# A change to a kernel

A Trainium2 kernel in Tile for eight cores. Each change is traced through the code before it is run; then its result is given, and at the end why.

## The inputs

From the reference program:

~~~python
kernel_name = 'mk_sandwich_d1_jaxref_r8_60c4e7'
~~~

The reference program's inputs, by name, type and shape, before any split over the cores:

~~~text
L0_attn_x: bfloat16 [2, 1024, 128]
L0_attn_Wq: bfloat16 [128, 1024]
L0_attn_Wk: bfloat16 [128, 1024]
L0_attn_Wv: bfloat16 [128, 1024]
L0_attn_Wo: bfloat16 [1024, 128]
L0_attn_bo: bfloat16 [128]
L0_attn_rel_pos_bias: bfloat16 [16, 128]
L0_ffn_Wfc_s: bfloat16 [128, 512]
L0_ffn_bfc_s: bfloat16 [512]
L0_ffn_Wproj_s: bfloat16 [512, 128]
L0_ffn_bproj_s: bfloat16 [128]
L0_ffn_Wr: bfloat16 [128, 8]
L0_ffn_Wfc: bfloat16 [8, 128, 512]
L0_ffn_bfc: bfloat16 [8, 512]
L0_ffn_Wproj: bfloat16 [8, 512, 128]
L0_ffn_bproj: bfloat16 [8, 128]
~~~

## The kernel

This version passes the check below.

~~~python
import functools
import numpy as np
import concourse.bass as bass
from concourse import mybir
from concourse.bass_isa import ReduceOp
ACT = mybir.ActivationFunctionType
ALU = mybir.AluOpType
F32, F16, BF16, U32, I32, U8 = mybir.dt.float32, mybir.dt.float16, mybir.dt.bfloat16, mybir.dt.uint32, mybir.dt.int32, mybir.dt.uint8
CORES = ("core_a", "core_b", "hbm")
GROUPS = [list(range(8))]
EPS = 1e-5
TRACE_MAX = 730.0
TRACE_PER_BIAS = 1200.0 / 64
def input_shard_spec():
    return {
        "L0_attn_Wq": (None, CORES),
        "L0_attn_Wk": (None, CORES),
        "L0_attn_Wv": (None, CORES),
        "L0_attn_rel_pos_bias": (CORES, None),
    }
def segments(par):
    def seg(j, off=0):
        c0 = (j + 1 - par) // 2
        return (j, c0, off)
    if par == 0:
        return [[seg(0)], [seg(2), seg(6, 384)], [seg(1), seg(5, 384)], [seg(3), seg(4, 256)]]
    return [[seg(0)], [seg(2), seg(6, 384)], [seg(1)], [seg(3), seg(7, 384)], [seg(4), seg(5, 256)]]
ORDER = [segments(0), segments(1)]
PAIRS = [[0, 1], [2, 3], [4, 5], [6, 8], [7]]
POOL_EM = {(0, 0), (0, 1), (1, 0), (1, 1), (1, 2)}
ACT_EV = {("q", 2)}
SPLIT_EV = set()
BRANCH = ("ex", 0, 0, 1)
LAST, HALVES = (1, 1, 4), [slice(0, 1), slice(1, 2)]
POOL_PP = (4, 5, 6, 8, 7)
SLOTS = {"S": 2, "m": 4}
FILL = 0.8
MM = 0.000513
def av_parts(par, b):
    k = len(ORDER[par])
    if (par, b) == (1, 1):
        return [((0, 1), 0, 4), ((2, 3), 0, 3), ((2, 3), 3, 4), ((2, 3), 4, 5)]
    return [((0, 1), 0, k), ((2,), 0, k), ((3,), 0, k)]
def graph():
    g = {}
    def add(key, eng, dur, deps, alloc=None, uses=(), row=False):
        g[key] = (eng, dur, list(deps), alloc, list(uses), row)
    for key, t in (("QK0", 8.15), ("xT0", 7.0), ("xTa", 9.55), ("E", 8.0), ("Wo", 17.5), ("Wf0", 13.0), ("Wf1", 16.0), ("Wp", 21.5)):
        add((key,), "X", t, [])
    add(("pj", "v", 0), "PE", 0.28, [("xT0",)], "m")
    add(("ev", "v", 0), "DVE", 0.6, [("pj", "v", 0)], None, [("pj", "v", 0)])
    for n, gr in [("k", 1), ("q", 2), ("k", 2), ("v", 1), ("k", 3), ("q", 1), ("v", 2), ("v", 3), ("q", 3)]:
        add(("pj", n, gr), "PE", 0.28, [("xTa",)], "m")
        act = (n, gr) in ACT_EV
        if (n, gr) in SPLIT_EV:
            add(("eh", n, gr), "ACT", 0.265, [("pj", n, gr)], None, [("pj", n, gr)])
            add(("ev", n, gr), "DVE", 0.331, [("pj", n, gr)], None, [("pj", n, gr)])
            continue
        add(("ev", n, gr), "ACT" if act else "DVE", 0.48 if act else 0.6, [("pj", n, gr)], None, [("pj", n, gr)])
    src = lambda n, gr: ([("QK0",)] if gr == 0 else [("ev", n, gr)]) + ([("eh", n, gr)] if (n, gr) in SPLIT_EV else [])
    prev = None
    for par in range(2):
        for b in range(2):
            for bi, bank in enumerate(ORDER[par]):
                js = [j for (j, _, _) in bank]
                deps = [d for j in js for d in src("k", 2 * b + j % 2)] + src("q", 2 * b + par) + ([prev] if prev else [])
                cols = sum((4 - c0) * 128 for (_, c0, _) in bank)
                q, e, m = ("qk", par, b, bi), ("ex", par, b, bi), ("em", par, b, bi)
                add(q, "PE", cols * MM, deps, "S", (), True)
                add(e, "ACT", 0.955 if (par, b, bi) == LAST else 0.905, [q], None, [q])
                single = len(bank) == 1
                pool = (par, bi) in POOL_EM
                add(m, "Pool" if pool else "DVE", (0.625 if single else 1.105) if pool else (0.21 if (par, b, bi) == LAST else 0.335),
                    [e, ("E",)])
                prev = q
            first = {}
            for k, (cs, b0, b1) in enumerate(av_parts(par, b)):
                need, cnt, vg = [], 0, set()
                for bi in range(b0, b1):
                    for (j, _, _) in ORDER[par][bi]:
                        c = sum(j <= 2 * c_ + par for c_ in cs)
                        if c:
                            cnt += 2 * c
                            need.append(("em", par, b, bi))
                            vg.add(("ev", "v", 2 * b + j % 2))
                a = ("av", par, b, k)
                cp = cs[0] // 2
                if cp not in first:
                    first[cp] = [a]
                    add(a, "PE", cnt * 0.034, need + list(vg), "m")
                else:
                    add(a, "PE", cnt * 0.034, need + list(vg) + [first[cp][-1]], None, [first[cp][0]])
                    first[cp].append(a)
            for cp in range(2):
                add(("nr", par, b, cp), "DVE", 0.56, [first[cp][-1]], None, [first[cp][0]])
                add(("ot", par, b, cp), "PE", 0.14, [("nr", par, b, cp)], "m")
                add(("oc", par, b, cp), "DVE", 0.335, [("ot", par, b, cp)], None, [("ot", par, b, cp)])
        add(("sd", par), "Pool", 0.12, [("oc", par, b, cp) for b in range(2) for cp in range(2)])
        add(("ld", par), "X", 2.2, [("sd", par)])
    for e in range(10):
        pool = e in POOL_PP
        dur = 0.1 if e == 9 else (1.105 if pool else 0.335)
        add(("pp", e), "Pool" if pool else "DVE", dur, [("Wf0" if e in (0, 1, 2, 3) else "Wf1",)])
    last = None
    for u in range(2):
        K = lambda n: (n, u)
        add(K("wo"), "PE", 0.62, [("ld", u), ("Wo",)], "m")
        add(K("s1"), "DVE", 0.62, [K("wo")], None, [K("wo")])
        add(K("p1"), "Pool", 0.505, [K("s1")])
        add(K("cv"), "DVE", 0.26, [K("wo")], None, [K("wo")])
        add(K("v2"), "DVE", 0.265, [K("cv"), K("p1")])
        add(K("p2"), "Pool", 0.505, [K("v2")])
        add(K("xi"), "DVE", 0.33, [K("s1"), K("p1")], None, [K("wo")])
        add(K("xn"), "DVE", 0.2, [K("xi"), K("p2")])
        add(K("x1"), "Pool", 0.55, [K("xi")])
        add(K("tp"), "PE", 0.07, [K("xn")], "m")
        add(K("xT"), "DVE", 0.135, [K("tp")], None, [K("tp")])
        add(K("rm"), "PE", 0.03, [K("xT"), ("pp", 9)], "m")
        add(K("rt"), "DVE", 0.36, [K("rm")], None, [K("rm")])
        add(K("rd"), "Pool", 0.35, [K("rt")])
        add(K("rg"), "ACT", 0.1, [K("rd")])
        add(K("ga"), "Pool", 1.0, [K("rg")])
        add(K("gt"), "PE", 0.07, [K("ga")], "m")
        add(K("gc"), "DVE", 0.135, [K("gt")], None, [K("gt")])
        for pr, es in enumerate(PAIRS):
            n = len(es)
            add(("up", u, pr), "PE", 0.225 * n, [K("xT")] + [("pp", e) for e in es] + ([("up", u, pr - 1)] if pr else []), "S")
            dur = 0.051 + 0.427 * n + (1.28 if u == 0 and pr == 0 else 0)
            deps = [("up", u, pr)] + ([("ex", 1, 1, 4)] if u == 0 else [])
            add(("ge", u, pr), "ACT", dur, deps, None, [("up", u, pr)])
            add(("dn", u, pr), "PE", 0.225 * n + (0.07 if 8 in es else 0), [("ge", u, pr), ("Wp",)] + ([K("gc")] if 8 in es else []), "m")
            add(("ac", u, pr), "DVE", 0.27 * n + (0.33 if pr == 3 else 0), [("dn", u, pr), K("ga")] + ([("ac", u, pr - 1)] if pr else []), None, [("dn", u, pr)])
        add(K("s3"), "DVE", 0.62, [("ac", u, 4)])
        add(K("p3"), "Pool", 0.505, [K("s3")])
        add(K("c3"), "DVE", 0.2, [K("s3")])
        add(K("z"), "DVE", 0.26, [K("c3"), K("p3"), K("x1")])
        add(K("so"), "Pool", 0.12, [K("z")])
        add(K("go"), "X", 2.2, [K("so")])
        add(K("do"), "X", 3.2, [K("go")])
    return g
BONUS = {}
EPS_T = 0.1
LAT = {("DVE", "DVE"): 0.125, ("PE", "PE"): 0.0, ("ACT", "ACT"): 0.0, ("Pool", "Pool"): 0.1}
def bonus(key):
    k = key[0]
    if k in ("av", "nr", "ot", "oc", "em") and key[1] == 0 or k == "sd" and key[1] == 0:
        return BON_A
    if k in ("wo", "s1", "p1", "cv", "v2", "xi", "p2", "xn", "tp", "xT", "rm", "rt", "rg", "ga", "gt", "gc", "up", "ge", "dn", "ac") and key[1] == 0:
        return BON_H
    return 0.0
BON_A, BON_H = 5.0, 0.0
def plan(start):
    g = graph()
    lat = lambda a, b: 0.0 if "X" in (a, b) else LAT.get((a, b), 0.19)
    succ = {k: [] for k in g}
    users = {k: [] for k in g}
    for k, (_, _, deps, _, uses, _) in g.items():
        for d in deps:
            succ[d].append(k)
        for t in uses:
            users[t].append(k)
    prio = {}
    def tail(k):
        if k not in prio:
            prio[k] = g[k][1] + max([tail(s) + lat(g[k][0], g[s][0]) for s in succ[k]], default=0.0)
        return prio[k]
    for k in g:
        tail(k)
    prio = {k: v + bonus(k) for k, v in prio.items()}
    free = dict(start)
    end, beg, order, slot = {}, {}, [], {}
    opened = {"S": [], "m": []}
    rowmode = False
    todo = list(g)
    while todo:
        cand = []
        for k in todo:
            eng, dur, deps, alloc, uses, row = g[k]
            if any(d not in end for d in deps):
                continue
            t = max([end[d] + lat(g[d][0], eng) for d in deps], default=0.0)
            if alloc:
                o = opened[alloc]
                if len(o) >= SLOTS[alloc]:
                    old = o[-SLOTS[alloc]]
                    if any(x not in end for x in users[old]):
                        continue
                    slot[k] = max([0.0] + [end[x] + 0.19 for x in users[old]])
                    t = max(t, slot[k])
            if eng != "X":
                t = max(t, free[eng])
                if eng == "PE" and row != rowmode:
                    t += 0.1
            cand.append((t, k))
        assert cand, todo
        t0 = min(c[0] for c in cand)
        e0 = {g[k][0] for t, k in cand if t <= t0 + 1e-9}
        pick = max(((prio[k], -t, k) for t, k in cand if g[k][0] in e0 and t <= t0 + (EPS_T if g[k][0] != "X" else 0)), key=lambda z: z[:2])
        k = pick[2]
        t = -pick[1]
        eng, dur, deps, alloc, uses, row = g[k]
        beg[k], end[k] = t, t + dur
        if eng != "X":
            free[eng] = t + dur
        if eng == "PE":
            rowmode = row
        if alloc:
            opened[alloc].append(k)
        order.append(k)
        todo.remove(k)
        if k == BRANCH:
            for e_ in free:
                free[e_] += 0.46
    return order, beg, end, g, slot
START = {"PE": 7.9, "ACT": 8.15, "DVE": 8.52, "Pool": 8.0}
def kernel(tc, ins, outs):
    nc = tc.nc
    x = ins["L0_attn_x"][:, :, :].rearrange("b t d -> (b t) d")
    out = outs[0][:, :, :].rearrange("b t d -> (b t) d")
    cst = np.zeros((128, 136), dtype=np.float16)
    cst[:, 0:128] = np.eye(128)
    cst[:, 128:136] = np.arange(8)
    cst_d = nc.inline_tensor(cst, name="cst_c")
    toep = nc.dram_tensor("toep", [2, 128, 384], F16)
    items = []
    H = {}
    def at(t, fn, *a):
        items.append((t, len(items), fn, a))
    with tc.sbuf_pool(name="sb", bufs=1) as sb, tc.sbuf_pool(name="wk", bufs=6) as wk, \
            tc.psum_pool(name="psS", bufs=2) as psS, tc.psum_pool(name="psM", bufs=4) as psM:
        T = lambda shape, dt, name: sb.tile(shape, dt, name=name)
        X0 = T([128, 4, 128], BF16, "X0")
        xq = T([128, 2, 128], BF16, "xq")
        W = {n: T([128, 128], BF16, "W" + n) for n in "qkv"}
        cs = T([128, 136], F16, "cs")
        eye = cs[:, 0:128]
        iota = T([128, 8], F32, "iota")
        rel = T([2, 128], BF16, "rel")
        Wo = T([128, 8, 128], BF16, "Wo")
        bo = T([1, 128], BF16, "bo")
        Wfr = T([128, 4616], BF16, "Wfr")
        Wfb = T([128, 4616], BF16, "Wfb")
        Wfc = T([128, 4616], F16, "Wfc")
        bpr = T([9, 128], BF16, "bpr")
        Wps = T([128, 4, 128], BF16, "Wps")
        Wpe = T([128, 8, 4, 128], BF16, "Wpe")
        Wf = lambda e: Wfc[:, e * 512:(e + 1) * 512]
        Wp = lambda e: Wps[:, :, :] if e == 8 else Wpe[:, e, :, :]
        ones = T([1, 128], BF16, "ones")
        gf = T([2, 384], F16, "gf")
        nb = T([2, 1], F32, "nb")
        E = T([128, 2, 256], F16, "E")
        dsrc = T([128, 256], F16, "dsrc")
        junk = T([128, 1], F32, "junk")
        QT = [T([128, 4, 128], F16, f"QT{g}") for g in range(4)]
        KT = [T([128, 4, 128], F16, f"KT{g}") for g in range(4)]
        V1 = [T([128, 4, 2, 65], F16, f"V{g}") for g in range(4)]
        xT0 = T([128, 4, 128], F16, "xT0")
        xTo = T([128, 2, 128], F16, "xTo")
        xTa = T([128, 8, 2, 128], F16, "xTa")
        recv = [T([128, 8, 128], F16, f"recv{p}") for p in range(2)]
        send = [T([128, 8, 128], F16, f"send{p}") for p in range(2)]
        gath = [T([64, 8, 2, 128], BF16, f"gath{p}") for p in range(2)]
        osend = [T([128, 128], BF16, f"osend{p}") for p in range(2)]
        Wfc_d, Wfs_d, Wr_d = ins["L0_ffn_Wfc"], ins["L0_ffn_Wfc_s"], ins["L0_ffn_Wr"]
        def wf_part(e0, e1):
            nc.sync.dma_start(out=Wfr[1:128, e0 * 512:e1 * 512].rearrange("p (e h) -> p e h", e=e1 - e0),
                              in_=Wfc_d[e0:e1, 1:128, :].rearrange("e d h -> d e h"))
        def wf_row(e0, e1):
            nc.sync.dma_start(out=Wfb[1:128, e0 * 512:e1 * 512].rearrange("p (e h) -> p e h", e=e1 - e0),
                              in_=Wfc_d[e0:e1, 0:1, :].rearrange("e d h -> d e h").to_broadcast([127, e1 - e0, 512]))
        def loads_a():
            nc.scalar.dma_start(out=X0[:], in_=x[0:1024, :].rearrange("(i q p) d -> q p i d", q=2, p=128)[0])
            pid = nc.sync.partition_id()
            nc.sync.dma_start(out=xq[:], in_=x[bass.ds(pid * 256, 256), :].rearrange("(u p) d -> p u d", p=128))
            nc.scalar.dma_start(out=rel[:], in_=ins["L0_attn_rel_pos_bias"][:, :])
            nc.sync.dma_start(out=W["v"][:], in_=ins["L0_attn_Wv"][:, :])
            nc.scalar.activation(junk[:], dsrc[:, 0:1], ACT.Exp)
            nc.scalar.dma_start(out=W["q"][:], in_=ins["L0_attn_Wq"][:, :])
            nc.scalar.dma_start(out=W["k"][:], in_=ins["L0_attn_Wk"][:, :])
            nc.scalar.dma_start(out=cs[:], in_=cst_d[:, :])
            wf_part(0, 2)
        def hold():
            nc.vector.memset(Wfb[:, 0:1], 0.0)
        def loads_c():
            q = nc.sync
            wf_row(0, 4)
            q.dma_start(out=Wfr[0:1, 0:4096], in_=ins["L0_ffn_bfc"][:, :].rearrange("(o e) h -> o (e h)", o=1))
            q.dma_start(out=Wfr[0:1, 4096:4608], in_=ins["L0_ffn_bfc_s"][:].rearrange("(o h) -> o h", o=1))
            q.dma_start(out=Wfr[1:128, 4608:4616], in_=Wr_d[1:128, :])
            q.dma_start(out=Wfb[1:128, 4608:4616], in_=Wr_d[0:1, :].to_broadcast([127, 8]))
            wf_part(2, 8)
            wf_row(4, 8)
            q.dma_start(out=Wfr[1:128, 4096:4608], in_=Wfs_d[1:128, :])
            q.dma_start(out=Wfb[1:128, 4096:4608], in_=Wfs_d[0:1, :].to_broadcast([127, 512]))
            q.dma_start(out=Wo[:], in_=ins["L0_attn_Wo"][:, :].rearrange("(r p) d -> p r d", p=128))
            q.dma_start(out=bo[:], in_=ins["L0_attn_bo"][:].rearrange("(o d) -> o d", o=1))
            q.dma_start(out=bpr[0:8, :], in_=ins["L0_ffn_bproj"][:, :])
            q.dma_start(out=bpr[8:9, :], in_=ins["L0_ffn_bproj_s"][:].rearrange("(o d) -> o d", o=1))
            q.dma_start(out=Wpe[:], in_=ins["L0_ffn_Wproj"][:, :, :].rearrange("e (p c) d -> p e c d", c=4))
            q.dma_start(out=Wps[:], in_=ins["L0_ffn_Wproj_s"][:, :].rearrange("(p c) d -> p c d", c=4))
        def prep(eng, lo, hi):
            eng.tensor_tensor(Wfc[:, lo:hi], Wfr[:, lo:hi], Wfb[:, lo:hi], ALU.subtract)
        mh = T([128, 8], F32, "mh")
        xn2 = [T([128, 128], F16, f"xn2{u}") for u in range(2)]
        mask = T([128, 256], U8, "mask")
        hind = T([128, 2], F32, "hind")
        chk = T([1, 1], I32, "chk")
        def setup():
            nc.vector.memset(dsrc[:], 0.25)
            nc.gpsimd.memset(gf[:, 0:127], 0.0)
            nc.gpsimd.memset(gf[:, 255:384], 1.0)
            nc.gpsimd.memset(mh[:], -0.5)
            nc.gpsimd.memset(hind[:], 0.0)
            nc.gpsimd.memset(hind[0:64, 0:1], 1.0)
            nc.gpsimd.memset(hind[64:128, 1:2], 1.0)
            for u in range(2):
                nc.gpsimd.memset(xn2[u][:, 0:1], 1.0)
            nc.gpsimd.memset(ones[:], 1.0)
            for g in range(4):
                nc.gpsimd.memset(V1[g][:, :, :, 64:65], 1.0)
            nc.vector.memset(Wfb[0:1], 0.0)
            nc.vector.memset(Wfr[0:1, 4608:4616], 0.0)
        def toeplitz_w():
            nc.vector.tensor_scalar(nb[:], rel[:, 0:1], -1.0 / 64, None, ALU.mult)
            nc.scalar.activation(gf[:, 127:255], rel[:, ::-1], ACT.Exp, bias=nb[:], scale=1.0 / 64)
            nc.sync.dma_start(out=toep[:, :, :], in_=gf[:].unsqueeze(1).to_broadcast([2, 128, 384]))
            tap = bass.AP(tensor=toep, offset=127, ap=[[383, 128], [128 * 384, 2], [1, 256]])
            nc.sync.dma_start(out=E[:, :, :], in_=tap)
        at(0.0, setup)
        at(0.1, loads_a)
        at(2.3, toeplitz_w)
        def dummy(n, cols=256):
            d = psM.tile([128, 512], F32, name="dum", tag="m")
            for _ in range(n):
                nc.tensor.matmul(d[:, 0:cols], dsrc[:, 0:128], dsrc[:, 0:cols], start=True, stop=True)
        st = T([128, 6, 6], F32, "st")
        mv = T([128, 6, 2], F32, "mv")
        ve = T([128, 6], F32, "ve")
        rs = T([128, 6], F32, "rs")
        nm = T([128, 6], F32, "nm")
        xn0 = T([128, 6, 128], F16, "xn0")
        blk = lambda i: X0[:, i, :] if i < 4 else xq[:, i - 4, :]
        def ln1_stats(lo, hi):
            for i in range(lo, hi):
                nc.vector.bn_stats(st[:, i, :], blk(i))
            for i in range(lo, hi):
                nc.vector.bn_aggr(mv[:, i, :], st[:, i, :])
            nc.vector.tensor_scalar(ve[:, lo:hi], mv[:, lo:hi, 1], EPS, None, ALU.add)
            nc.gpsimd.tensor_tensor(rs[:, lo:hi], ve[:, lo:hi], mh[:, lo:hi], ALU.pow)
        xc = T([128, 2, 128], F32, "xc")
        def ln1_nm(lo, hi):
            nc.vector.scalar_tensor_tensor(nm[:, lo:hi], mv[:, lo:hi, 0], -1.0, rs[:, lo:hi], ALU.mult, ALU.mult)
        def ln1_norm(lo, hi, act=False):
            for i in range(lo, hi):
                if act:
                    nc.scalar.activation(xn0[:, i, :], blk(i), ACT.Identity, bias=nm[:, i:i + 1], scale=rs[:, i:i + 1])
                else:
                    nc.vector.tensor_scalar(xn0[:, i, :], blk(i), mv[:, i, 0:1], rs[:, i:i + 1], ALU.subtract, ALU.mult)
        tps = {}
        def ln1_t(lo, hi):
            k = lo // 4
            if k not in tps:
                tps[k] = psM.tile([128, 4, 128], F16, name=f"tp1{k}", tag="m")
            for i in range(lo, hi):
                nc.tensor.transpose(tps[k][:, i - 4 * k, :], xn0[:, i, :], eye)
        def ln1_c(k):
            if k:
                nc.vector.tensor_copy(xTo[:], tps[k][:, 0:2, :])
            else:
                nc.scalar.activation(xT0[:], tps[k][:], ACT.Copy)
        def own():
            nc.vector.tensor_copy(iota[:], cs[:, 128:136])
            for u in range(2):
                nc.vector.tensor_scalar(xc[:, u, :], xq[:, u, :], mv[:, 4 + u, 0:1], None, ALU.subtract)
        gaps = {}
        cur = [None]
        def fill(region):
            n = max(0.0, gaps.get(cur[0], 0.0) - 0.25) / 0.131 * (0.5 if (cur[0] or "-")[0] == "wo" else FILL)
            w = min(256, region.shape[-1])
            for _ in range(int(n * 256 / w)):
                nc.tensor.matmul(region[:, 0:w], dsrc[:, 0:128], dsrc[:, 0:w], start=True, stop=True)
        def emit(key):
            cur[0] = key
            run[key[0]](*key[1:])
        def xsrc(g, i):
            if g == 0:
                return xT0[:, i, :]
            b, par = g // 2, g % 2
            return xTa[:, 4 * b + i, par, :]
        def xall(g):
            if g == 0:
                return xT0[:, :, :]
            b, par = g // 2, g % 2
            return xTa[:, 4 * b:4 * b + 4, par, :]
        ps = {}
        def psum(key, shape, dt, tag):
            pool = psS if tag == "S" else psM
            ps[key] = pool.tile(shape, dt, name="p" + key[0], tag=tag)
            return ps[key]
        def pj(n, g):
            p = psum(("pj", n, g), [128, 4, 128], F32, "m")
            fill(p[:].rearrange("p a b -> p (a b)"))
            if n == "v":
                for i in range(4):
                    nc.tensor.matmul(p[:, i, :], xsrc(g, i), W["v"][:], start=True, stop=True)
            else:
                nc.tensor.matmul(p[:], W[n][:], xall(g), start=True, stop=True)
        def ev(n, g, act=None):
            p = ps["pj", n, g]
            if n == "v":
                src, dst = p[:].rearrange("p i (h e) -> p i h e", h=2), V1[g][:, :, :, 0:64]
            elif (n, g) in SPLIT_EV:
                src, dst = p[:, 2:4], (QT if n == "q" else KT)[g][:, 2:4]
            else:
                src, dst = p[:], (QT if n == "q" else KT)[g][:]
            if act if act is not None else (n, g) in ACT_EV:
                nc.scalar.activation(dst, src, ACT.Copy)
            else:
                nc.vector.tensor_copy(dst, src)
        def eh(n, g):
            nc.scalar.activation((QT if n == "q" else KT)[g][:, 0:2], ps["pj", n, g][:, 0:2], ACT.Copy)
        Pt = {(par, b, bi): T([128, 2, 512], F16, f"P{par}{b}{bi}") for par in range(2) for b in range(2) for bi in range(len(ORDER[par]))}
        where = {}
        Sd = {}
        def qk(par, b, bi):
            S = psum(("qk", par, b, bi), [128, 2, 512], F32, "S")
            fill(S[:, 0, :])
            for (j, c0, off) in ORDER[par][bi]:
                n = (4 - c0) * 128
                for h in range(2):
                    hs = slice(64 * h, 64 * h + 64)
                    nc.tensor.matmul(S[:, h, off:off + n], KT[2 * b + j % 2][hs, j // 2, :],
                                     QT[2 * b + par][hs, c0:4, :].rearrange("p a b -> p (a b)"), start=True, stop=True)
        def ex(par, b, bi):
            P = Pt[par, b, bi]
            for hs in HALVES if (par, b, bi) == LAST else [slice(0, 2)]:
                nc.scalar.activation(P[:, hs], ps["qk", par, b, bi][:, hs], ACT.Exp, scale=1.0 / 64)
            Sd["P", par, b, bi] = P
            for (j, c0, off) in ORDER[par][bi]:
                where[par, b, j] = (P, c0, off)
        def em(par, b, bi):
            P = Sd["P", par, b, bi]
            bank = ORDER[par][bi]
            eng = nc.gpsimd if (par, bi) in POOL_EM else nc.vector
            kinds = [1 if j % 2 == par else 0 for (j, _, _) in bank]
            Ek = [E[:, :, 128:256], E[:, :, 0:128]]
            if len(bank) == 1:
                pv, ev = P[:, :, 0:128], Ek[kinds[0]]
            else:
                off = bank[1][2]
                pv = P[:].rearrange("p h (s q) -> p h s q", s=512 // 128)[:, :, 0:off // 128 + 1:off // 128, :]
                if kinds[0] == kinds[1]:
                    ev = Ek[kinds[0]].unsqueeze(2).to_broadcast([128, 2, 2, 128])
                else:
                    ev = E[:].rearrange("p h (k q) -> p h k q", k=2)
                    if kinds[0] == 0:
                        ev = ev[:, :, ::-1, :]
            for hs in HALVES if (par, b, bi) == LAST else [slice(0, 2)]:
                eng.tensor_tensor(pv[:, hs], pv[:, hs], ev[:, hs], ALU.mult)
        def av(par, b, k):
            parts = av_parts(par, b)
            cs_, b0, b1 = parts[k]
            cp = cs_[0] // 2
            lead = min(i for i, p_ in enumerate(parts) if p_[0][0] // 2 == cp)
            first = k == lead
            if first:
                ps["O", par, b, cp] = psum(("av", par, b, k), [128, 2, 2, 65], F32, "m")
                fill(ps["O", par, b, cp][:].rearrange("p a b c -> p (a b c)"))
            O = ps["O", par, b, cp]
            for h in range(2):
                for c in cs_:
                    js = [j for bank in ORDER[par][b0:b1] for (j, _, _) in bank if j <= 2 * c + par]
                    for j in js:
                        P, c0, off = where[par, b, j]
                        o = off + (c - c0) * 128
                        nc.tensor.matmul(O[:, c % 2, h, :], P[:, h, o:o + 128], V1[2 * b + j % 2][:, j // 2, h, :],
                                         start=first, stop=True, skip_group_check=True)
                        first = False
        def nr(par, b, cp):
            O = ps["O", par, b, cp]
            r = wk.tile([128, 2, 2, 1], F32, name="r")
            nc.vector.reciprocal(r[:], O[:, :, :, 64:65])
            on = wk.tile([128, 2, 2, 64], F16, name="on")
            nc.vector.tensor_tensor(on[:], O[:, :, :, 0:64], r[:].to_broadcast([128, 2, 2, 64]), ALU.mult)
            Sd["on", par, b, cp] = on
        def ot(par, b, cp):
            on = Sd["on", par, b, cp]
            t = psum(("ot", par, b, cp), [128, 2, 128], F16, "m")
            fill(t[:].rearrange("p a b -> p (a b)").bitcast(F32))
            for c in range(2):
                nc.tensor.transpose(t[:, c, :], on[:, c].rearrange("p h e -> p (h e)"), eye)
        def oc(par, b, cp):
            nc.vector.copy_predicated(send[par][:, 4 * b + 2 * cp:4 * b + 2 * cp + 2, :].rearrange("p a b -> p (a b)"), mask[:],
                                      ps["ot", par, b, cp][:].rearrange("p a b -> p (a b)"))
        G = {}
        def guard_a():
            p = psM.tile([128, 2, 64], F32, name="gA", tag="m")
            for k, n in enumerate("qk"):
                for h in range(2):
                    hs = slice(64 * h, 64 * h + 64)
                    nc.tensor.matmul(p[hs, k, :], W[n][:, hs], W[n][:, hs], start=True, stop=True)
            A = T([128, 2, 64], F32, "gAs")
            nc.scalar.activation(A[:], p[:], ACT.Copy)
            G["A"] = A
        def guard_r():
            dr = T([2, 128], F32, "gdr")
            nc.gpsimd.tensor_scalar(dr[:], rel[:], rel[:, 0:1], TRACE_PER_BIAS, ALU.subtract, ALU.mult)
            G["dr"] = dr
        def guard_n():
            A = G["A"]
            N = psM.tile([128, 2, 64], F32, name="gN", tag="m")
            for k in range(2):
                for h in range(2):
                    hs = slice(64 * h, 64 * h + 64)
                    nc.tensor.matmul(N[hs, k, :], A[hs, k, :], A[hs, 1 - k, :], start=True, stop=True)
            G["N"] = N
        def guard_s():
            G["Ns"] = T([128, 64], F32, "gNs")
            nc.scalar.activation(G["Ns"][:], G["N"][:, 1, :], ACT.Copy)
        def guard_b():
            pr = T([128, 64], F32, "gpr")
            G["tr"] = T([128, 1], F32, "gtr")
            nc.vector.scalar_tensor_tensor(pr[:], G["N"][:, 0, :], 1.0, G["Ns"][:], ALU.mult, ALU.mult, accum_out=G["tr"][:])
            em_ = T([2, 1], F16, "gem")
            nc.vector.tensor_reduce(em_[:], G["dr"][:], axis=mybir.AxisListType.X, op=ALU.max, apply_absolute_value=True)
            G["em"] = em_
        def guard_c():
            v = psM.tile([1, 2], F32, name="gv", tag="m")
            nc.tensor.matmul(v[:], G["tr"][:], hind[:], start=True, stop=False)
            nc.tensor.matmul(v[:], G["em"][:], cs[0:2, 0:2], start=False, stop=True)
            G["v"] = v
        def guard_e():
            v = G["v"]
            le = T([1, 2], F32, "gle")
            both = T([1, 1], F32, "gboth")
            nc.vector.tensor_scalar(le[:], v[:], TRACE_MAX, None, ALU.is_le)
            nc.gpsimd.tensor_tensor(both[:], le[:, 0:1], le[:, 1:2], ALU.mult)
            nc.gpsimd.tensor_scalar(chk[:], both[:], -1.0, 1.0, ALU.mult, ALU.add)
        def guard_d():
            G["rv"] = nc.values_load_multi_w_load_instructions(
                chk[0:1, 0:1], min_val=0, max_val=1, skip_runtime_bounds_check_because="a flag made by a comparison")[1][0]
        def guard_if():
            with tc.If(G["rv"] > 0):
                fallback()
        fb = dict(row=T([2, 384], F32, "frow"), Bt=T([128, 2, 256], F32, "fB"), K=T([128, 2048], F16, "fK"),
                  Q=T([128, 2048], F16, "fQ"), V=T([128, 2048], F16, "fV"), S=T([128, 8, 1024], F32, "fS"),
                  R=T([128, 1024], F32, "fR"), M=T([128, 1024], F32, "fM"))
        bt_d = nc.dram_tensor("toepb", [2, 128, 384], F32)
        def fallback():
            Sp = [psS.tile([128, 1024], F32, name="fSp", tag="S") for _ in range(2)]
            Mp = [psM.tile([128, 512], F32, name="fM", tag="m") for _ in range(4)]
            sem = tc.alloc_semaphore("fallback")
            done = [0, None]
            def op(eng, name, *a, n=1, **kw):
                if done[0] and (eng is not done[1] or n > 1):
                    eng.wait_ge(sem, done[0])
                getattr(eng, name)(*a, **kw).then_inc(sem, n)
                done[0] += n
                done[1] = eng if eng is nc.tensor else None
            v, pe, act, sp, gp = nc.vector, nc.tensor, nc.scalar, nc.sync, nc.gpsimd
            row, Bt, Kf, Qf, Vf, Ss, R, M = [fb[k][:] for k in ("row", "Bt", "K", "Q", "V", "S", "R", "M")]
            Pf = [Pt[k][:].rearrange("p h q -> p (h q)") for k in sorted(Pt)[-8:]]
            fin = tc.alloc_semaphore("fallback_done")
            used = [row, Bt, Kf, Qf, Vf, Ss, R, M, xTa[:], rel[:], mask[:], E[:], QT[0][:], send[0][:], send[1][:], bt_d[:, :, :]]
            used += Pf + [t[:] for t in Sp + Mp] + [W[n][:] for n in "qkv"] + [Pt[0, 0, bi][:] for bi in range(2)]
            with tc.tile_critical(name="true_max", done={(fin, 1): used}):
                op(v, "memset", row[:, 0:128], -1e30)
                op(v, "memset", row[:, 255:384], 0.0)
                op(v, "tensor_scalar", row[:, 127:255], rel[:, ::-1], rel[:, 0:1], None, ALU.subtract)
                op(v, "memset", Ss, -1e30)
                op(sp, "dma_start", out=bt_d[:, :, :], in_=row.unsqueeze(1).to_broadcast([2, 128, 384]), n=16)
                op(sp, "dma_start", out=Bt, in_=bass.AP(tensor=bt_d, offset=127, ap=[[383, 128], [128 * 384, 2], [1, 256]]), n=16)
                for n, dst in (("k", Kf), ("q", Qf), ("v", Vf)):
                    for g in range(4):
                        if n == "v":
                            for i in range(4):
                                op(pe, "matmul", Mp[g][:, i * 128:(i + 1) * 128], xTa[:, 2 * g + i // 2, i % 2, :], W[n][:], start=True, stop=True)
                        else:
                            op(pe, "matmul", Mp[g][:], W[n][:], xTa[:, 2 * g:2 * g + 2].rearrange("p r u f -> p (r u f)"), start=True, stop=True)
                    for g in range(4):
                        op(act, "activation", dst[:, g * 512:(g + 1) * 512], Mp[g][:], ACT.Copy)
                for b in range(2):
                    t0 = b * 1024
                    for h in range(2):
                        hs = slice(64 * h, 64 * h + 64)
                        for j in range(8):
                            for q0 in range(j // 4 * 512, 1024, 512):
                                op(pe, "matmul", Sp[j % 2][:, q0:q0 + 512], Kf[hs, t0 + j * 128:t0 + j * 128 + 128],
                                   Qf[hs, t0 + q0:t0 + q0 + 512], start=True, stop=True)
                            if j % 2:
                                for i in (j - 1, j):
                                    op(act, "activation", Ss[:, i, i * 128:], Sp[i % 2][:, i * 128:], ACT.Copy)
                        for j in range(8):
                            d = slice(j * 128, min(j * 128 + 256, 1024))
                            op(v, "tensor_tensor", Ss[:, j, d], Ss[:, j, d], Bt[:, h, 0:d.stop - d.start], ALU.add)
                        op(v, "tensor_reduce", R, Ss.rearrange("p j q -> p q j"), axis=mybir.AxisListType.X, op=ALU.max)
                        op(gp, "partition_all_reduce", M, R, 128, ReduceOp.max)
                        op(v, "tensor_tensor", Ss, Ss, M.unsqueeze(1).to_broadcast([128, 8, 1024]), ALU.subtract)
                        for j in range(8):
                            op(act, "activation", Pf[j], Ss[:, j, :], ACT.Exp, scale=1.0 / 64)
                        for j in range(1, 8):
                            op(v, "tensor_tensor", R, R if j > 1 else Pf[0], Pf[j], ALU.add)
                        op(gp, "partition_all_reduce", M, R, 128, ReduceOp.add)
                        op(v, "reciprocal", M, M)
                        for k in range(2):
                            for j in range(4 * k + 4):
                                op(pe, "matmul", Mp[k][:], Vf[:, t0 + j * 128:t0 + j * 128 + 128], Pf[j][:, k * 512:(k + 1) * 512],
                                   start=(j == 0), stop=(j == 4 * k + 3))
                        for k in range(2):
                            for par in range(2):
                                sl = slice(k * 512, (k + 1) * 512)
                                op(v, "tensor_tensor", send[par][hs, 4 * b + 2 * k:4 * b + 2 * k + 2, :],
                                   Mp[k][hs, :].rearrange("p (c a q) -> p c a q", a=2, q=128)[:, :, par, :],
                                   M[hs, sl].rearrange("p (c a q) -> p c a q", a=2, q=128)[:, :, par, :], ALU.mult)
                op(v, "memset", mask[:], 0)
                op(v, "memset", E[:], 1.0)
                op(v, "memset", W["q"][:], 0.0)
                op(v, "memset", QT[0][:], 0.0)
                for bi in range(2):
                    op(v, "memset", Pt[0, 0, bi][:], 1.0)
                v.wait_ge(sem, done[0])
                v.memset(fb["R"][:], 0.0).then_inc(fin, 1)
        F = {0: {}, 1: {}}
        LN_SRC = {"1": lambda u: ps["wo", u][:], "2": lambda u: F[u]["x1"][:], "3": lambda u: F[u]["acc"][0][:]}
        def ln_stats(k, u):
            s6 = wk.tile([128, 6], F32, name="st2")
            m2 = wk.tile([128, 2], F32, name="mv2")
            v2 = wk.tile([128, 1], F32, name="ve2")
            nc.vector.bn_stats(s6[:], LN_SRC[k](u))
            nc.vector.bn_aggr(m2[:], s6[:])
            nc.vector.tensor_scalar(v2[:], m2[:, 1:2], EPS, None, ALU.add)
            F[u]["m" + k], F[u]["v" + k] = m2, v2
        def ln_pow(k, u):
            r2 = wk.tile([128, 1], F32, name="rs2")
            nc.gpsimd.tensor_tensor(r2[:], F[u]["v" + k][:], mh[:, 0:1], ALU.pow)
            F[u]["r" + k] = r2
        def ln_cen(k, u):
            t = wk.tile([128, 128], F32, name="cen")
            nc.vector.tensor_scalar(t[:], LN_SRC[k](u), F[u]["m" + k][:, 0:1], None, ALU.subtract)
            F[u]["t" + k] = t
        def wo(u):
            y = psum(("wo", u), [128, 128], F32, "m")
            fill(y[:])
            nc.tensor.matmul(y[:], ones[:], bo[:], start=True, stop=False)
            for r in range(8):
                nc.tensor.matmul(y[:], recv[u][:, r, :], Wo[:, r, :], start=False, stop=(r == 7))
        def cv(u):
            prod = wk.tile([128, 128], F32, name="prod")
            c2 = wk.tile([128, 1], F32, name="c2")
            nc.vector.scalar_tensor_tensor(prod[:], ps["wo", u][:], 2.0 / 128, xc[:, u, :], ALU.mult, ALU.mult, accum_out=c2[:])
            F[u]["c2"] = c2
        def v2(u):
            a2 = wk.tile([128, 1], F32, name="a2")
            b2 = wk.tile([128, 1], F32, name="b2")
            nc.vector.tensor_scalar(a2[:], F[u]["m1"][:, 1:2], F[u]["r1"][:], F[u]["c2"][:], ALU.mult, ALU.add)
            nc.vector.tensor_scalar(b2[:], a2[:], F[u]["r1"][:], ve[:, 4 + u:5 + u], ALU.mult, ALU.add)
            F[u]["v2"] = b2
        def xi(u):
            mr = wk.tile([128, 1], F32, name="mr")
            nc.vector.tensor_tensor(mr[:], F[u]["m1"][:, 0:1], F[u]["r1"][:], ALU.mult)
            x1c = sb.tile([128, 128], F32, name=f"x1c{u}")
            nc.vector.scalar_tensor_tensor(x1c[:], ps["wo", u][:], F[u]["r1"][:], xc[:, u, :], ALU.mult, ALU.add)
            F[u].update(x1c=x1c, mr=mr)
        def x1(u):
            dm = wk.tile([128, 1], F32, name="dm")
            nc.gpsimd.tensor_tensor(dm[:], mv[:, 4 + u, 0:1], F[u]["mr"][:], ALU.subtract)
            x1_ = sb.tile([128, 128], F32, name=f"x1{u}")
            nc.gpsimd.tensor_scalar(x1_[:], F[u]["x1c"][:], dm[:], None, ALU.add)
            F[u]["x1"] = x1_
        def xn(u):
            nc.vector.tensor_scalar(xn2[u][:, 1:128], F[u]["x1c"][:, 1:128], F[u]["mr"][:], F[u]["r2"][:],
                                    ALU.subtract, ALU.mult)
        def tp(u):
            t = psum(("tp", u), [128, 256], F16, "m")
            fill(t[:].bitcast(F32))
            nc.tensor.transpose(t[:, 0:128], xn2[u][:], eye)
        def xT(u):
            xT_ = sb.tile([128, 128], F16, name=f"xT2{u}")
            nc.vector.tensor_copy(xT_[:], ps["tp", u][:, 0:128])
            F[u]["xT"] = xT_
        def rm(u):
            lp = psum(("rm", u), [128, 8], F32, "m")
            nc.tensor.matmul(lp[:], F[u]["xT"][:], Wfc[:, 4608:4616], start=True, stop=True)
        def rt(u):
            m8 = wk.tile([128, 8], F32, name="m8")
            i8 = wk.tile([128, 8], U32, name="i8")
            nc.vector.max_with_indices(m8[:], i8[:], ps["rm", u][:])
            F[u].update(m8=m8, i8=i8)
        def rd(u):
            d = wk.tile([128, 1], F32, name="d")
            nc.gpsimd.tensor_tensor(d[:], F[u]["m8"][:, 1:2], F[u]["m8"][:, 0:1], ALU.subtract)
            fi = wk.tile([128, 2], F32, name="fi")
            nc.gpsimd.tensor_copy(fi[:], F[u]["i8"][:, 0:2])
            F[u].update(d=d, fi=fi)
        def rg(u):
            th = wk.tile([128, 1], F32, name="th")
            nc.scalar.activation(th[:], F[u]["d"][:], ACT.Tanh, scale=0.5)
            F[u]["th"] = th
        def ga(u):
            th, fi = F[u]["th"], F[u]["fi"]
            g1 = wk.tile([128, 1], F32, name="g1")
            g2 = wk.tile([128, 1], F32, name="g2")
            nc.gpsimd.tensor_scalar(g1[:], th[:], -0.5, 0.5, ALU.mult, ALU.add)
            nc.gpsimd.tensor_scalar(g2[:], th[:], 0.5, 0.5, ALU.mult, ALU.add)
            ga_ = wk.tile([128, 8], F32, name="ga")
            gb = wk.tile([128, 8], F32, name="gb")
            gate = sb.tile([128, 9], F32, name=f"gate{u}")
            gate16 = wk.tile([128, 9], F16, name="gate16")
            nc.gpsimd.tensor_scalar(ga_[:], iota[:], fi[:, 0:1], g1[:], ALU.is_equal, ALU.mult)
            nc.gpsimd.tensor_scalar(gb[:], iota[:], fi[:, 1:2], g2[:], ALU.is_equal, ALU.mult)
            nc.gpsimd.memset(gate[:, 8:9], 1.0)
            nc.gpsimd.tensor_tensor(gate[:, 0:8], ga_[:], gb[:], ALU.add)
            nc.gpsimd.tensor_copy(gate16[:], gate[:])
            F[u].update(gate=gate, gate16=gate16)
        def gt(u):
            nc.tensor.transpose(psum(("gt", u), [9, 128], F16, "m")[:], F[u]["gate16"][:], eye)
        def gc(u):
            gT = sb.tile([9, 128], F16, name=f"gT{u}")
            nc.vector.tensor_copy(gT[:], ps["gt", u][:])
            F[u].update(gT=gT)
        def up(u, pr):
            Hh = psum(("up", u, pr), [128, 2, 512], F32, "S")
            fill(Hh[:, 0, :])
            for k, e in enumerate(PAIRS[pr]):
                for c in range(4):
                    nc.tensor.matmul(Hh[:, k, c * 128:(c + 1) * 128], Wf(e)[:, c::4], F[u]["xT"][:],
                                     start=True, stop=True)
        def ge(u, pr):
            n = len(PAIRS[pr])
            h = wk.tile([128, 2, 512], F16, name="h")
            nc.scalar.activation(h[:, 0:n, :], ps["up", u, pr][:, 0:n, :], ACT.Gelu_apprx_tanh)
            F[u, pr] = h
        def dn(u, pr):
            h = F[u, pr]
            Y = psum(("dn", u, pr), [128, 2, 128], F32, "m")
            fill(Y[:].rearrange("p a b -> p (a b)"))
            for k, e in enumerate(PAIRS[pr]):
                for c in range(4):
                    nc.tensor.matmul(Y[:, k, :], h[:, k, c * 128:(c + 1) * 128], Wp(e)[:, c, :],
                                     start=(c == 0), stop=(c == 3 and e < 8))
                if e == 8:
                    nc.tensor.matmul(Y[:, k, :], F[u]["gT"][:], bpr[:], start=False, stop=True)
        def ac(u, pr):
            Y = ps["dn", u, pr]
            if pr == 0:
                F[u]["acc"] = [sb.tile([128, 128], F32, name=f"acc{u}{k}") for k in range(2)]
            acc, gate = F[u]["acc"], F[u]["gate"]
            for k, e in enumerate(PAIRS[pr]):
                a, y, g_ = acc[k][:], Y[:, k, :], gate[:, e:e + 1]
                if pr == 0:
                    nc.vector.tensor_scalar(a, y, g_, None, ALU.mult)
                elif e == 8:
                    nc.vector.tensor_tensor(a, y, a, ALU.add)
                else:
                    nc.vector.scalar_tensor_tensor(a, y, g_, a, ALU.mult, ALU.add)
            if pr == 3:
                nc.vector.tensor_tensor(acc[0][:], acc[0][:], acc[1][:], ALU.add)
        def z(u):
            nc.vector.scalar_tensor_tensor(osend[u][:], F[u]["t3"][:], F[u]["r3"][:], F[u]["x1"][:], ALU.mult, ALU.add)
        def do(u):
            nc.sync.dma_start(out=out.rearrange("(r u p t) d -> u p r (t d)", r=8, u=2, t=2)[u],
                              in_=gath[u][:].rearrange("p r t d -> p r (t d)"))
        def pp(e):
            lo, hi = (e * 512, e * 512 + 512) if e < 9 else (4608, 4616)
            prep(nc.gpsimd if e in POOL_PP else nc.vector, lo, hi)
        with tc.collective(replica_groups=GROUPS, sems=5,
                           shared_outs=[xTa[:], recv[0][:], recv[1][:], gath[0][:], gath[1][:]]) as cc:
            s = cc.sems
            def bcast(k, dst, src, wait=True, **kw):
                n = cc.remote_dma_broadcast_einops(dst[:], src[:], remote_sem=s[k], **kw)
                cc.wait_inc(s[k], n, acquire=[dst[:]])
            def gather_x():
                n = cc.remote_dma_broadcast_einops(xTa[:].rearrange("p r u f -> p r (u f)"), xTo[:].rearrange("p u f -> p (u f)"),
                                                   remote_sem=s[0], repeat="R P F -> S P R F")
                cc.wait_inc(s[0], n, acquire=[xTa[:]])
            at(0.5, dummy, 15)
            at(2.7, ln1_stats, 0, 2)
            at(2.8, ln1_stats, 2, 4)
            at(2.6, guard_r)
            at(2.85, guard_a)
            at(2.86, dummy, 2)
            at(2.87, guard_n)
            at(2.88, dummy, 5)
            at(4.55, ln1_nm, 0, 2)
            at(4.6, ln1_stats, 4, 6)
            at(4.65, ln1_norm, 0, 1, True)
            at(4.66, guard_s)
            at(4.67, ln1_norm, 1, 2, True)
            at(5.3, ln1_norm, 2, 4)
            at(5.4, ln1_t, 0, 4)
            at(5.41, guard_b)
            at(5.45, dummy, 1)
            at(5.46, guard_c)
            at(6.0, ln1_norm, 4, 6)
            at(6.1, ln1_t, 4, 6)
            at(6.11, guard_e)
            at(6.15, ln1_c, 0)
            at(6.2, ln1_c, 1)
            at(6.25, gather_x)
            at(6.7, lambda: nc.gpsimd.memset(mask[:], 1))
            at(6.76, guard_d)
            at(6.5, pj, "q", 0)
            at(6.51, ev, "q", 0, False)
            at(6.6, pj, "k", 0)
            at(6.61, ev, "k", 0, True)
            at(6.7, dummy, 3)
            at(6.75, own)
            at(7.0, hold)
            at(7.1, loads_c)
            def sd(par):
                bcast(1 + par, recv[par], send[par], rearrange="R P S F -> S P R F")
            def so(u):
                bcast(3 + u, gath[u], osend[u], repeat="R (P t) F -> S P R t F", sizes=dict(t=2))
            run = dict(pj=pj, ev=ev, qk=qk, ex=ex, em=em, av=av, nr=nr, ot=ot, oc=oc, sd=sd, so=so, wo=wo, x1=x1, cv=cv, v2=v2, xi=xi, eh=eh,
                       xn=xn, tp=tp, xT=xT, rm=rm, rt=rt, rd=rd, rg=rg, ga=ga, gt=gt, gc=gc, up=up, ge=ge, dn=dn, ac=ac,
                       z=z, do=do, pp=pp)
            for k in "123":
                run["s" + k] = functools.partial(ln_stats, k)
                run["p" + k] = functools.partial(ln_pow, k)
                run["c" + k] = functools.partial(ln_cen, k)
            order, beg, end, g, slot = plan(START)
            idle = START["PE"]
            for key in order:
                if g[key][0] == "PE":
                    gaps[key] = beg[key] - max(idle, slot.get(key, 0.0))
                    idle = end[key]
                if key[0] in run:
                    at(8.3, emit, key)
                if key == BRANCH:
                    at(8.3, guard_if)
            with tc.manual_schedule():
                for _, _, fn, a in sorted(items, key=lambda z: (z[0], z[1])):
                    fn(*a)
~~~

## The check

Each version is built for the chip and then run in the instruction-level simulator with its race detector on. The run must end, and the outputs must be finite and agree with the reference within bounds. A version can fail by a data race, a semaphore race, a deadlock, NaN or inf, wrong values, a read of memory that it has not written, or a refusal by the build. The simulator fills memory that was never written with NaN and refuses most reads of bytes that still belong to an earlier tile. Tile gives a tile its slot at its first write; tiles of one tag take their slots in the order in which the code first writes them, while other ready work may be reordered; a deadlock over slots is found when the kernel is built.

## Change 1, to the kernel above

~~~diff
--- before.py
+++ after.py
@@ -101,14 +101,14 @@
         pool = e in POOL_PP
         dur = 0.1 if e == 9 else (1.105 if pool else 0.335)
         add(("pp", e), "Pool" if pool else "DVE", dur, [("Wf0" if e in (0, 1, 2, 3) else "Wf1",)])
-    last = None
+    add(("lt",), "ACT", 1.28, [("ex", 1, 1, 4)])
     for u in range(2):
         K = lambda n: (n, u)
         add(K("wo"), "PE", 0.62, [("ld", u), ("Wo",)], "m")
-        add(K("s1"), "DVE", 0.62, [K("wo")], None, [K("wo")])
+        add(K("s1"), "DVE", 0.41, [K("wo")], None, [K("wo")])
         add(K("p1"), "Pool", 0.505, [K("s1")])
         add(K("cv"), "DVE", 0.26, [K("wo")], None, [K("wo")])
-        add(K("v2"), "DVE", 0.265, [K("cv"), K("p1")])
+        add(K("v2"), "Pool", 0.4, [K("cv"), K("p1")])
         add(K("p2"), "Pool", 0.505, [K("v2")])
         add(K("xi"), "DVE", 0.33, [K("s1"), K("p1")], None, [K("wo")])
         add(K("xn"), "DVE", 0.2, [K("xi"), K("p2")])
@@ -118,19 +118,19 @@
         add(K("rm"), "PE", 0.03, [K("xT"), ("pp", 9)], "m")
         add(K("rt"), "DVE", 0.36, [K("rm")], None, [K("rm")])
         add(K("rd"), "Pool", 0.35, [K("rt")])
-        add(K("rg"), "ACT", 0.1, [K("rd")])
+        add(K("rg"), "ACT", 0.1, [K("rd")] + ([("lt",)] if u == 0 else []))
         add(K("ga"), "Pool", 1.0, [K("rg")])
         add(K("gt"), "PE", 0.07, [K("ga")], "m")
         add(K("gc"), "DVE", 0.135, [K("gt")], None, [K("gt")])
         for pr, es in enumerate(PAIRS):
             n = len(es)
             add(("up", u, pr), "PE", 0.225 * n, [K("xT")] + [("pp", e) for e in es] + ([("up", u, pr - 1)] if pr else []), "S")
-            dur = 0.051 + 0.427 * n + (1.28 if u == 0 and pr == 0 else 0)
-            deps = [("up", u, pr)] + ([("ex", 1, 1, 4)] if u == 0 else [])
+            dur = 0.051 + 0.427 * n
+            deps = [("up", u, pr)] + ([("lt",)] if u == 0 else [])
             add(("ge", u, pr), "ACT", dur, deps, None, [("up", u, pr)])
             add(("dn", u, pr), "PE", 0.225 * n + (0.07 if 8 in es else 0), [("ge", u, pr), ("Wp",)] + ([K("gc")] if 8 in es else []), "m")
             add(("ac", u, pr), "DVE", 0.27 * n + (0.33 if pr == 3 else 0), [("dn", u, pr), K("ga")] + ([("ac", u, pr - 1)] if pr else []), None, [("dn", u, pr)])
-        add(K("s3"), "DVE", 0.62, [("ac", u, 4)])
+        add(K("s3"), "DVE", 0.41, [("ac", u, 4)])
         add(K("p3"), "Pool", 0.505, [K("s3")])
         add(K("c3"), "DVE", 0.2, [K("s3")])
         add(K("z"), "DVE", 0.26, [K("c3"), K("p3"), K("x1")])
@@ -626,14 +626,15 @@
         def ln_stats(k, u):
             s6 = wk.tile([128, 6], F32, name="st2")
             m2 = wk.tile([128, 2], F32, name="mv2")
-            v2 = wk.tile([128, 1], F32, name="ve2")
             nc.vector.bn_stats(s6[:], LN_SRC[k](u))
             nc.vector.bn_aggr(m2[:], s6[:])
-            nc.vector.tensor_scalar(v2[:], m2[:, 1:2], EPS, None, ALU.add)
-            F[u]["m" + k], F[u]["v" + k] = m2, v2
+            F[u]["m" + k] = m2
         def ln_pow(k, u):
             r2 = wk.tile([128, 1], F32, name="rs2")
-            nc.gpsimd.tensor_tensor(r2[:], F[u]["v" + k][:], mh[:, 0:1], ALU.pow)
+            if k == "2":
+                nc.gpsimd.tensor_tensor(r2[:], F[u]["v2"][:], mh[:, 0:1], ALU.pow)
+            else:
+                nc.gpsimd.tensor_scalar(r2[:], F[u]["m" + k][:, 1:2], EPS, -0.5, ALU.add, ALU.pow)
             F[u]["r" + k] = r2
         def ln_cen(k, u):
             t = wk.tile([128, 128], F32, name="cen")
@@ -653,8 +654,8 @@
         def v2(u):
             a2 = wk.tile([128, 1], F32, name="a2")
             b2 = wk.tile([128, 1], F32, name="b2")
-            nc.vector.tensor_scalar(a2[:], F[u]["m1"][:, 1:2], F[u]["r1"][:], F[u]["c2"][:], ALU.mult, ALU.add)
-            nc.vector.tensor_scalar(b2[:], a2[:], F[u]["r1"][:], ve[:, 4 + u:5 + u], ALU.mult, ALU.add)
+            nc.gpsimd.tensor_scalar(a2[:], F[u]["m1"][:, 1:2], F[u]["r1"][:], F[u]["c2"][:], ALU.mult, ALU.add)
+            nc.gpsimd.tensor_scalar(b2[:], a2[:], F[u]["r1"][:], ve[:, 4 + u:5 + u], ALU.mult, ALU.add)
             F[u]["v2"] = b2
         def xi(u):
             mr = wk.tile([128, 1], F32, name="mr")
~~~

### Trace

1. Hunks in order.
   - `graph`: `last = None` goes, and a key `("lt",)` on ACT comes, depending on `("ex", 1, 1, 4)`.
   - `s1`, `s3`: planned durations 0.62 to 0.41. `v2`: planned engine DVE to Pool.
   - `rg`, `ge`: for u=0 they depend on `("lt",)`. The 1.28 moves from `ge` to `lt`.
   - `ln_stats`: the tile `ve2` and its add disappear, and `F[u]["v"+k]` is no longer set.
   - `ln_pow`: k "2" keeps `tensor_tensor` with `mh`. Others use `tensor_scalar(..., EPS, -0.5, ALU.add, ALU.pow)` on `nc.gpsimd`.
   - `v2`: its two `tensor_scalar` calls move to `nc.gpsimd`.
   No PSUM shape, semaphore or DMA changes.

2. Does removing `last` leave a dangling name? The printed `graph` uses `LAST` (upper case) and `prev`. No line reads `last`. The name was dead.

3. Can `("lt",)` break the planner or emission? `bonus(key)` tests `k in (...) and key[1] == 0`. "lt" is in neither tuple and is not "sd", so `key[1]` is never evaluated on the one-element key. It has no alloc and no uses, and `START` holds "ACT". At emission, `if g[key][0] == "PE"` is false and `if key[0] in run` is false, since `run` has no "lt", so nothing is emitted. Existing keys such as `("E",)` take the same route. Successors find it through `succ`, and the cycle question closes because `lt` depends only on `ex(1,1,4)`, which no `rg` or `ge` feeds.

4. Who writes `F[u]["v2"]` before `p2`? `ln_stats` formerly wrote "v1" and "v3"; no "s2" key is in the graph. `v2(u)` ends with `F[u]["v2"] = b2`, and `p2` depends on `K("v2")`, so the Python entry exists when `ln_pow("2", u)` runs. For k "1" and "3" the new read is `F[u]["m"+k][:, 1:2]`, set by `ln_stats`, and `p1` depends on `s1`, `p3` on `s3`. Does anything else read "v1" or "v3"? `ln_cen` reads "m", `z` reads "t3", "r3" and "x1", and `xi` reads "m1" and "r1". No reader remains.

5. Operands of the new Pool `v2`: `m1[:, 1:2]` SBUF F32, pointer scalars `r1` and `c2` F32 [128,1]; then `a2`, `r1`, `ve[:, 4+u:5+u]`, all F32 in SBUF. The rule that GpSimd cannot touch PSUM is met: `c2` is the `accum_out` of `cv`, a `wk` tile, and `ps["wo", u]` is read only by DVE instructions. Two pointer scalars share F32. The same form, `tensor_scalar` with two pointers on `nc.gpsimd`, differs from `ga` only in the ops: there `is_equal, mult` with `fi` and `g1`; here mult, add.

6. Writers: `ve[:, 4:6]` comes from `ln1_stats(4, 6)` at 4.6, before any planned key at 8.3. `c2` comes from `cv`, a dependency of `v2`. `r1` comes from `p1`, likewise. `a2` to `b2` to `r2` is a chain on Pool. The Trainium skill's GPSIMD page warns that consecutive Pool instructions are no barrier between cores; each here reads the partitions its own core wrote, and Tile tracks the read-after-write besides.

7. Is `tensor_scalar` with `ALU.pow` legal on Pool? The kernel already runs `ALU.pow` on `nc.gpsimd` through `tensor_tensor` in `ln1_stats`, and immediates in `tensor_scalar` on Pool in `guard_e`. The combination is new; the Trainium skill does not say which ops that form takes. Value: (var + 1e-5)^-0.5, identical in meaning to the old add then pow with `mh` = -0.5. With var at least 0 the base stays positive. This is the residual doubt about the build.

8. Slots of `wk` (6 per tag): `mv2` gets s1 and s3 for two u, 4 tiles. `rs2` gets p1, p2, p3 twice, 6 tiles, exactly 6 slots. `a2`, `b2` 2 each. `ve2` vanishes. None wraps.

9. Could the reshuffled order break the `tc.If`, whose `fallback` takes both S and all four m tiles? An open tile before it, read after it, would block. Order up to `BRANCH` by hand: `pj v 0` starts at 7.9. `qk(0,0,0)` at 8.15+0.1=8.25, 512*0.000513=0.263, ends 8.513. `ex` starts 8.703, ends 9.608. `qk(0,0,1)` ends about 8.776. `ev v 0` is at 8.52. `ex(0,0,1)` starts 9.608. The third `qk` has slot 9.608+0.19. The `pj` keys on xTa would start 9.55+0.1=9.65 after row mode. So `ex(0,0,1)` is taken first at 9.608, by start time. PE's starts are too far apart for the EPS_T window to let priority in. The changed tails do not enter here, so the branch position holds.

10. Does the planner still honour PSUM after the branch? For each alloc, `old = o[-SLOTS[alloc]]` must have all users in `end`, so the emitted order always frees before reuse. `uses` still match readers: `s1`, `cv`, `xi` read `wo`; `v2` has none and reads none. Could the greedy choice stall at `assert cand`? Say dn 0, 1, 2, 4 fill m; `ac` 0 needs `ga`, which needs `rg`, `lt` and `rd`, no further m tile. `ac` 0 then frees one for `gt`, and `ac` 1 one for `dn` 3. Progress remains.

11. Tag `h` is unmodelled: 10 `ge` tiles on 6 slots. A cycle could close with the seventh `ge` and later `up` keys on PE ahead of the first `dn`. `dn(0,0)` is ready right after `ge(0,0)` and after Wp at 21.5; u=1 cannot reach `up` until its own `ld`, `wo` and router chain has run. Not plausible with these durations.

12. Does moving `rg` after `lt` change results? Tanh with `scale=0.5` reads the same `d`. Only table timing moves, and any table load is a compiler matter.

13. Weighing: the riskiest new access is Pool reading `c2`, `m1` and `ve` in `v2`, closed by `[K("cv"), K("p1")]` and by all three lying in SBUF. What remains is the untested pow form of `tensor_scalar` and an unlikely slot cycle from the new order. The expected outcome is that the check passes.

Verdict before the run: it passes the check (chance of passing: 88 in 100).

### Result

The version was refused by the build.

~~~text
AssertionError: tensor_scalar on nc.gpsimd: op0=add and op1=pow must each be one of bypass, add, subtract, mult, max, min, is_equal, is_gt, is_ge, is_le, is_lt, the Pool engine's TENSOR_SCALAR op set (neuron-cc: NCC_IXCG966 "Instruction engine check failed (Pool)"; a bit-vector op pair is a Vector-engine-only form there, NCC_IBIR766). not_equal and the bit-vector ops run on nc.vector.tensor_scalar; divide, pow, mod and abs_max on neither engine's tensor_scalar
~~~

## Trying a fix

The build refuses `tensor_scalar` on `nc.gpsimd` with `op0=add` and `op1=pow`: `pow` is outside the op set that the message lists, and neither engine's `tensor_scalar` has it. The one printed call with that pair is the `else` branch of `ln_pow`, which change 1 added for k "1" and "3" with `EPS, -0.5, ALU.add, ALU.pow`. Step 7 left this form as a doubt. The moved calls in `v2` use `mult` and `add`, both listed, and k "2" still takes `pow` through `tensor_tensor`, as `ln1_stats` does in the passing kernel. A repair can form variance plus `EPS` with a listed op and raise it to -0.5 through `tensor_tensor` with `mh`. Doing both on Pool inside `ln_pow` keeps the addition off the Vector engine, as the change intended; putting it back into `ln_stats` would not.

~~~diff
--- before.py
+++ after.py
@@ -635,5 +635,7 @@
                 nc.gpsimd.tensor_tensor(r2[:], F[u]["v2"][:], mh[:, 0:1], ALU.pow)
             else:
-                nc.gpsimd.tensor_scalar(r2[:], F[u]["m" + k][:, 1:2], EPS, -0.5, ALU.add, ALU.pow)
+                e2 = wk.tile([128, 1], F32, name="ve2")
+                nc.gpsimd.tensor_scalar(e2[:], F[u]["m" + k][:, 1:2], EPS, None, ALU.add)
+                nc.gpsimd.tensor_tensor(r2[:], e2[:], mh[:, 0:1], ALU.pow)
             F[u]["r" + k] = r2
         def ln_cen(k, u):
~~~

Both calls have forms already in the passing kernel: an add with `None` on Pool in `x1`, and `tensor_tensor` with `ALU.pow` in `ln1_stats`. Tag `ve2` returns with four tiles on six slots, so its space and count match the original. The plan's keys and durations stay as changed, so the order does too. What remains is that this order has never been built past the refusal and could hide a slot deadlock; that seems unlikely. Chance of passing: 90 in 100.

The patched version passed the check.

The run confirms that splitting the pair into a Pool add and a `tensor_tensor` pow cures the refusal, and that the `mult`, `add` calls of `v2` build on Pool; the patched version was not run on a chip. It gives up the single fused instruction. `p1` and `p3` keep the planned 0.505 although each now issues two Pool instructions; no run tested another duration.

## Why change 1 failed

An op that the engine accepts in one instruction need not be legal in another: each op of a Pool `tensor_scalar` is held to that instruction's own set. The rule comes from the message. Before the change, these lines were safe because Vector added `EPS` into `ve2` and Pool took the power in a `tensor_tensor`, with the exponent held in a tile.

The trace in hindsight. Step 7 asked the right question, whether `tensor_scalar` with `ALU.pow` is legal on Pool, and then left it as "residual doubt". It leaned on two halves: pow through `tensor_tensor` in `ln1_stats`, and `tensor_scalar` immediates in `guard_e`. Neither shows the pair. The printed code held a hint: everywhere else Pool `tensor_scalar` uses only mult, add, subtract and `is_equal`, while each pow goes through `tensor_tensor` with the constant tile `mh`, a tile filled with -0.5 that an immediate would make needless. That suggests that the direct form was unavailable, though the rule itself is printed only in the message. Step 13 then ranked Pool's reads in `v2` as the riskiest access, which the patched version shows to be accepted.

Step 9's `qk` and `ex` times are 0.03 too early: `pj v 0` holds PE from 7.9 to 8.18, so `qk(0,0,0)` starts at 8.28, not 8.25, and `ex(0,0,0)` ends near 9.638, not 9.608. `ex(0,0,1)` still comes before the `pj` keys at 9.65, so the branch position stands, but by 0.012 and not 0.042. Step 8 leaves out the `wk` tags `r` and `on`, which take eight tiles each on six slots. Step 10 says that `ga` needs no further `m` tile; it does, because `rd` waits for `rt` and `rt` for `rm`, which opens one, so the example holds only if `rm` already has its tile. Step 11 puts the router chain before u=1's `up`, but `up` depends on `xT` and not on `rm` or `rt`. Both slot arguments were sketches, not proofs. The patched version keeps the changed plan, and it built and ran without a slot deadlock.

To carry over. When a change fuses two ops into one `tensor_scalar` on `nc.gpsimd`, check each op against that instruction's own set on Pool; pow accepted in `tensor_tensor` there does not make it legal in `tensor_scalar`.
